# A change to a kernel

A Trainium2 kernel in raw Bass. Each change is traced through the code before it is run; then its result is given, and at the end why.

## The inputs

From the reference program:

~~~python
kernel_name = 'mk_gnn_resnorm_d2_gnn_r64_e0b596'
~~~

The reference program's inputs, by name, type and shape:

~~~text
x: float32 [100000, 32]
src: int32 [25000]
dst: int32 [25000]
edge_attr_16: float32 [25000, 16]
L0_gnn_drone_feat: float32 [64, 16]
L0_gnn_node_W: float32 [64, 32]
L0_gnn_node_b: float32 [64]
L0_gnn_drone_W: float32 [64, 16]
L0_gnn_drone_b: float32 [64]
L0_gnn_convW0: float32 [256, 64]
L0_gnn_att_src0: float32 [4, 64]
L0_gnn_att_dst0: float32 [4, 64]
L0_gnn_convb0: float32 [64]
L0_gnn_ln_g0: float32 [64]
L0_gnn_ln_b0: float32 [64]
L0_gnn_convW1: float32 [256, 64]
L0_gnn_att_src1: float32 [4, 64]
L0_gnn_att_dst1: float32 [4, 64]
L0_gnn_convb1: float32 [64]
L0_gnn_ln_g1: float32 [64]
L0_gnn_ln_b1: float32 [64]
L0_gnn_out_W: float32 [32, 64]
L0_gnn_out_b: float32 [32]
L1_gnn_W_bond: float32 [16, 1024]
L1_gnn_b_bond: float32 [1024]
L1_gnn_W_ih: float32 [96, 32]
L1_gnn_W_hh: float32 [96, 32]
L1_gnn_b_ih: float32 [96]
L1_gnn_b_hh: float32 [96]
~~~

## The kernel

This version passes the check below. Parts that the changes do not touch are left out, as marked.

~~~python
import numpy as np
import concourse.bass as bass
from concourse import mybir
from contextlib import ExitStack
F32 = mybir.dt.float32
I32 = mybir.dt.int32
ALU = mybir.AluOpType
ACT = mybir.ActivationFunctionType
AX = mybir.AxisListType
P = 128
N_NODES, N_EDGES = 100000, 25000
XF, HF, HEADS, BONDF, STEPS = 32, 64, 4, 16, 4
T = -(-N_EDGES // P)
# ... lines 14 to 17 left out
BT = 28
EB = T // BT
QB = BT // 4
# ... lines 21 to 24 left out
GRU0, DSTB = 19, -(-T * XF // 512)
# ... lines 26 to 36 left out
W_H0A, W_H0B = 0, P
W_XW = [2 * P, 2 * P + 512]
W_IH = W_XW[1] + 512
W_HH = W_IH + 3 * P
W_COL = W_HH + 3 * P
(C_NODEB, C_DRONEB, C_OUTB, C_BIHR, C_BIHZ, C_BIHN, C_BHHR, C_BHHZ, C_BHHN) = range(9)
# ... lines 43 to 48 stand in the diff
V_OB = V_OA + P
V_DW = V_OB + P
V_DF = V_DW + P
V_END = V_DF + 1
D_WC = [0, P]
D_OA, D_OB = 2 * P, 3 * P
D_RS, D_RD = [4 * P, 4 * P + 24], [4 * P + 48, 4 * P + 72]
D_C0 = 4 * P + 96
D_BC = [D_C0 + 1, D_C0 + 2]
# ... lines 58 to 61 left out
D_END = D_LC + 24
def build(nc, x, src, dst, attr, consts, weights, prep, bondw, sel, out):
    ctx = ExitStack()
    with ctx:
        def sem(name):
            return ctx.enter_context(nc.semaphore(name))
        def dram(name, shape, dt):
            return nc.dram_tensor(name, shape, dt, kind="Internal").ap()
        lists = dram("lists", (2, HEAD + P * SORT_T), F32)
        edge_tab = dram("edge_tab", (EP, PAY), F32)
        sort_s = dram("sort_s", (EP, PAY), F32)
        h1_tab = dram("h1_tab", (NROWS, HF), F32)
        x1_tab = dram("x1_tab", (NROWS, XF), F32)
        x1d_tab = dram("x1d_tab", (NP, XF), F32)
        outd = dram("outd", (P, T * XF), F32)
# ... lines 77 to 82 stand in the diff
        def sb(name, words):
            return ctx.enter_context(nc.sbuf_tensor(name, [P, words], F32))
        kc = sb("kc", K_END)
        wt = sb("wt", W_END)
        dv = sb("dv", D_END)
        r1 = sb("r1", T * HF)
        r2 = sb("r2", T * HF)
        r3 = sb("r3", 2 * QB * 512)
        stage = sb("stage", 2 * BT * HF)
        l12 = sb("l12", 12 * T)
        alpha = sb("alpha", 2 * T * HEADS)
        nst = sb("nst", PAY * T)
        small = sb("small", 23 * T + 5 * P + 300)
        ps = ctx.enter_context(nc.psum_tensor("ps", [P, 8, 512], F32))
        def k(c, n=P):
            return kc[:, c:c + n]
        ident = k(K_ID)
        def col(c):
            return wt[:, W_COL + c:W_COL + c + 1]
        def dcol(c):
            return dv[:, c:c + 1]
# ... lines 104 to 113 left out
        row_f, row_r, row_fn, row_rn, row_fs = (carve(P) for _ in range(5))
# ... lines 115 to 117 left out
        def barrier(eng, who, clear=()):
            ends[who] += 1
            eng.drain().then_inc(phase_ended, 1)
            if who == "sp":
                eng.wait_ge(phase_ended, 4 * ends[who])
                for s in clear:
                    eng.sem_clear(s)
                eng.sem_inc(phase_begins, 1)
            else:
                eng.wait_ge(phase_begins, ends[who])
        def phase_sems(phase, names):
            return [nc.alloc_semaphore(name=f"{phase}_{n}") for n in names.split()]
        def phase_over(sems):
            for s in sems:
                nc.release_semaphore(s)
# ... lines 133 to 154 left out
        prep_pe, prep_dve = sem("prep_pe"), sem("prep_dve")
# ... lines 156 to 162 left out
        h0t = r3[:, 2 * T:2 * T + 2 * P]
        pos_fill = alpha[:, 128:128 + NP // P].bitcast(I32)
        def prep_sp(sp):
            sp.dma_start(kc[:], consts).then_inc(ld, 16)
            sp.dma_start(wt[:], weights).then_inc(ld, 16)
# ... lines 168 to 176 left out
        def prep_dve_(dve):
            v = nc.vector
            v.memset(fill[:, 0:64], FAR).then_inc(sentinel_ready, 1)
# ... lines 180 to 197 stand in the diff
            v.tensor_tensor(dcol(D_C0), dcol(D_C0), col(C_DRONEB), ALU.add)
            for l in range(2):
                v.tensor_single_scalar(dv[:, D_WC[l]:D_WC[l] + P], ps[:, 1 + l, 0:P], 1.0 / HEADS, ALU.mult)
                v.tensor_copy(dv[:, D_RS[l]:D_RS[l] + 24], ps[:, 1 + l, 128:152])
                v.tensor_copy(dv[:, D_RD[l]:D_RD[l] + 24], ps[:, 1 + l, 152:176])
                v.tensor_copy(dcol(D_BC[l]), ps[:, 1 + l, 176:177])
            v.tensor_copy(dv[:, D_OA:D_OA + 2 * P], ps[:, 3, 0:2 * P])
            v.tensor_copy(h0t, ps[:, 4, 0:2 * P])
            v.tensor_tensor(k(K_J64), ident, k(K_C64), ALU.subtract)
            v.tensor_tensor(dv[:, D_J32:D_J32 + P], ident, k(K_C32), ALU.subtract)
            v.tensor_copy(dcol(D_OBC), ps[:, 3, 256:257])
            v.tensor_tensor(dcol(D_BR), col(C_BIHR), col(C_BHHR), ALU.add)
            v.tensor_tensor(dcol(D_BZ), col(C_BIHZ), col(C_BHHZ), ALU.add).then_inc(prep_dve, 1)
            dve.wait_ge(prep_dve, 3)
# ... lines 212 to 217 stand in the diff
            mm(ps[:, 0, 0:1], pw[:, V_DW:V_DW + P], pw[:, V_DF:V_DF + 1], start=True, stop=True)
            for l in range(2):
# ... lines 220 to 234 left out
            for h in range(2):
                w = nc.tensor.transpose(ps[:, 4, h * P:(h + 1) * P],
                                        wt[:, (W_H0A, W_H0B)[h]:(W_H0A, W_H0B)[h] + P], ident)
            w.then_inc(prep_pe, 1)
            pe.wait_ge(prep_dve, 3)
            for d, r in ((0, D_RS[0]), (1, D_RD[0])):
# ... lines 241 to 246 stand in the diff
        src_t, dst_t = r3[:, 0:T].bitcast(I32), r3[:, T:2 * T].bitcast(I32)
        pay_s = nst[:].rearrange("p (t c) -> p t c", c=PAY)
        pay_si = nst[:].bitcast(I32).rearrange("p (t c) -> p t c", c=PAY)
        W = 2 * SORT_T
        pair = [r3[:, 2 * T + i * W:2 * T + (i + 1) * W] for i in range(2)]
        turn_sign = r3[:, 2 * T + 2 * W:2 * T + 2 * W + 7 * P].rearrange("p (k c) -> p k c", k=7)
# ... lines 253 to 377 left out
        def tiles(regions, n, words):
            out, at_ = [], [[x_, 0] for x_ in regions]
            for _ in range(n):
                x_ = next(x_ for x_ in at_ if x_[0].shape[1] - x_[1] >= words)
# ... lines 382 to 395 left out
        def blk(ap, b):
            return ap[bass.ds(b, 1)].rearrange("o p f -> (o p) f")
# ... lines 398 to 542 left out
        def dense_dve(dve):
            v = nc.vector
            def scaled(at_, d, z, bias, rs, rooted, done):
                after(dve, rooted, at_, d)
                v.scalar_tensor_tensor(out=rs, in0=z, scalar=bias, in1=rs, op0=ALU.add, op1=ALU.mult).then_inc(done, 1)
            def shifted(at_, d, l, tn, scaled_, done):
                after(dve, scaled_, at_, d)
                v.tensor_scalar(tn, tn, col(C_G[l]), col(C_B[l]), ALU.mult, ALU.add).then_inc(done, 1)
            def added(at_, d, tn, h, new, shifted_, done):
                after(dve, shifted_, at_, d)
                v.scalar_tensor_tensor(out=new, in0=tn, scalar=0.0, in1=h, op0=ALU.max, op1=ALU.add).then_inc(done, 1)
            def body(at_):
# ... lines 555 to 576 left out
                if at_.has(-3):
                    scaled(at_, -3, ps[:, 6, :], dcol(D_OBC), rs4, n_r4, n_f4)
            dense_rounds(dve, body)
        def pairs(eng, first, n, body):
            if n - first > 1:
                with eng.Fori(first // 2, n // 2) as i:
                    body(2 * i, i, 2)
            if n % 2:
                body(n - 1, n // 2, 1)
        kt = r2[:, 7256:7256 + T]
        border = [r2[:, 7512 + P * i:7640 + P * i] for i in range(3)]
        nfl = [0]
        def flags_dve(dve, order):
            v = nc.vector
            def chain(ins):
                ins.then_inc(fl, 1)
# ... lines 593 to 637 left out
        def carry_dve(dve, ends, kk, row, op0, op1, first, reverse=False):
            v = nc.vector
            def chain(ins):
                ins.then_inc(tl_d, 1)
                ntl["d"] += 1
            chain(v.tensor_copy(end_c[:, 0:kk], ends))
            ntl["p"] += 1
            dve.wait_ge(tl_p, ntl["p"])
            if reverse:
                v.memset(lanes[0:kk, P:P + 1], first)
                chain(v.tensor_tensor_scan(lanes[0:kk, 0:P][:, ::-1], row[0:kk, :][:, ::-1],
                                           ps[0:kk, 6, 0:P][:, ::-1], first, op0, op1))
            else:
                v.memset(lanes[0:kk, 0:1], first)
                chain(v.tensor_tensor_scan(lanes[0:kk, 1:P + 1], row[0:kk, :], ps[0:kk, 6, 0:P], first,
                                           op0, op1))
            ntl["p"] += 1
            dve.wait_ge(tl_p, ntl["p"])
            chain(v.tensor_copy(carry[:, 0:kk], ps[:, 7, 0:kk]))
            dve.wait_ge(tl_d, ntl["d"])
        def carry_pe(pe, kk, reverse=False):
# ... lines 659 to 661 left out
            tr(ps[0:kk, 6, 0:P], end_c[:, 0:kk], ident).then_inc(tl_p, 1)
            ntl["pe_d"] += 1
            pe.wait_ge(tl_d, ntl["pe_d"])
# ... lines 665 to 672 stand in the diff
        stg = [stage[:, s * BT * HF:(s + 1) * BT * HF] for s in range(2)]
        ht = [r3[:, s * QB * 512:(s + 1) * QB * 512].rearrange("p (q h d c) -> p q h d c", q=QB, h=2, d=2)
              for s in range(2)]
        ht_flat = [r3[:, s * QB * 512:(s + 1) * QB * 512] for s in range(2)]
        xtb = [r2[:, s * QB * 256:(s + 1) * QB * 256] for s in range(2)]
        l12v = l12[:].rearrange("p (j t) -> p j t", j=12)
        alv = alpha[:].rearrange("p (t d h) -> p t d h", d=2, h=HEADS)
        def gat_logits0():
            sems = phase_sems("g0", "in0 in1 tr xt hm ht lg l12 free st off")
            s_in = sems[0:2]
            s_tr, s_xt, s_hm, s_ht, s_lg, s_l12, s_free, s_st, s_off = sems[2:]
            phase_over(sems)
            COUPLES = [(0, 2), (2, 2), (4, 2), (6, 1)]
            NC = len(COUPLES)
            def sp_(sp):
                def load(b, slot):
                    sp.dma_start(stg[slot].rearrange("p (d c) -> p d c", d=2),
                                 r1[:].rearrange("p (d c) -> p d c", d=2)[:, :, bass.ds(b * SB, SB)])\
                        .then_inc(s_in[slot], 16)
                def body(b, half, slot, ahead=True):
                    if ahead:
                        sp.wait_ge(s_tr, NC * b + 1)
                        sp.sem_inc(s_off, 1)
                        sp.wait_ge(x_in, b + 2)
# ... lines 697 to 703 stand in the diff
                sp.wait_ge(x_in, 1)
                sp.sem_inc(s_free, 2)
# ... lines 706 to 710 left out
            def pe_(pe):
                mm, tr = nc.tensor.matmul, nc.tensor.transpose
                def body(b, half, slot):
                    pe.wait_ge(s_in[slot], 16 * half + 16)
                    for c, (q0, nq) in enumerate(COUPLES):
                        w, g = NC * b + c, c % 2
                        pe.wait_ge(s_xt, w + 1)
                        for q in range(nq):
                            for d in range(2):
                                t = tr(ps[:, g, (2 * q + d) * P:(2 * q + d + 1) * P],
                                       stg[slot][:, d * SB + (q0 + q) * P:d * SB + (q0 + q + 1) * P], ident)
# ... lines 722 to 730 stand in the diff
                            pe.wait_ge(s_l12, b + 1)
                        for q in range(q0, q0 + nq):
                            for d in range(2):
                                m = mm(ps[:, 6 + slot, 48 * q:48 * q + 48],
                                       xtb[slot][:, q * 256 + d * P:q * 256 + (d + 1) * P],
                                       dv[:, D_XL[d]:D_XL[d] + 48], start=d == 0, stop=d == 1)
                    m.then_inc(s_lg, 1)
                loop(pe, EB, body)
            def act_(act):
                a = nc.scalar.activation
                def body(b, half, slot):
                    act.wait_ge(s_free, b + 1)
                    for c, (q0, nq) in enumerate(COUPLES):
                        w, g = NC * b + c, c % 2
# ... lines 745 to 752 stand in the diff
                loop(act, EB, body)
            def dve_(dve):
                def body(b, half, slot):
                    dve.wait_ge(s_lg, b + 1)
                    nc.vector.tensor_tensor(
                        l12v[:, :, bass.ds(b * BT, BT)], ps[:, 6 + slot, 0:12 * BT].rearrange("p (t j) -> p j t", j=12),
                        dv[:, D_LC:D_LC + 12].unsqueeze(2).broadcast_to([P, 12, BT]), ALU.add).then_inc(s_l12, 1)
                dve.sem_inc(s_l12, 2)
                loop(dve, EB, body)
            return sp_, pe_, act_, dve_, sems
        def gat_logits(l):
            sems = phase_sems(f"g{l}", "in0 in1 inh0 inh1 tr xt hm ht lg l12 free st off")
            s_in, s_inh = sems[0:2], sems[2:4]
            s_tr, s_xt, s_hm, s_ht, s_lg, s_l12, s_free, s_st, s_off = sems[4:]
            phase_over(sems)
            ahead_ht = 2 * l
            def sp_(sp):
                def load(b, slot):
                    if l == 0:
                        sp.dma_start(stg[slot].rearrange("p (d c) -> p d c", d=2),
# ... lines 773 to 779 stand in the diff
                                     ).then_inc(s_inh[slot], 16)
                def body(b, half, slot, ahead=True):
# ... lines 782 to 786 left out
                    sp.wait_ge(s_ht, QB * b + QB + ahead_ht)
                    sp.dma_start(blk(ht_dram[l], b), ht_flat[slot]).then_inc(s_st, 16)
                    if l == 0:
                        sp.dma_start(blk(xt_dram, b), xtb[slot]).then_inc(s_st, 16)
                    sp.wait_ge(s_st, (32 - 16 * l) * b + (32 - 16 * l))
# ... lines 792 to 799 left out
            def pe_(pe):
                mm, tr = nc.tensor.matmul, nc.tensor.transpose
                def body(b, half, slot):
                    pe.wait_ge(s_in[slot], 16 * half + 16)
                    if l == 1:
                        pe.wait_ge(s_inh[slot], 16 * half + 16)
                    def logits(q):
                        pe.wait_ge(s_ht, QB * b + q + 1 + ahead_ht)
                        for h in range(2):
                            o = ps[:, 4 + slot, (2 * q + h) * 24:(2 * q + h) * 24 + 24]
                            mm(o, ht[slot][:, q, h, 0, :], dv[:, D_RS[l]:D_RS[l] + 24], start=True, stop=False)
                            m = mm(o, ht[slot][:, q, h, 1, :], dv[:, D_RD[l]:D_RD[l] + 24],
                                   start=False, stop=True)
                        m.then_inc(s_lg, 1)
                    for q in range(QB):
                        pe.wait_ge((s_xt, s_ht)[l], QB * b + q + 1)
                        if l == 0:
                            tr(ps[:, q % 2, 0:P], stg[slot][:, q * P:(q + 1) * P], ident)
                            tr(ps[:, q % 2, P:2 * P], stg[slot][:, SB + q * P:SB + (q + 1) * P],
                               ident).then_inc(s_tr, 1)
                            pe.wait_ge(s_xt, QB * b + q + 3)
                            rhs = xtb[slot][:, q * 256:(q + 1) * 256]
                            mm(ps[:, 2 + q % 2, 0:256], wt[:, W_H0A:W_H0A + P], rhs, start=True, stop=True)
                            mm(ps[:, 2 + q % 2, 256:512], wt[:, W_H0B:W_H0B + P], rhs,
                               start=True, stop=True).then_inc(s_hm, 1)
                        else:
                            tr(ps[:, q % 2, 0:P], stg[slot][:, (2 * q) * P:(2 * q + 1) * P], ident)
                            tr(ps[:, q % 2, P:2 * P], stg[slot][:, (2 * q + 1) * P:(2 * q + 2) * P],
                               ident).then_inc(s_tr, 1)
                        if q:
                            logits(q - 1)
                    logits(QB - 1)
                loop(pe, EB, body)
            def act_(act):
                a = nc.scalar.activation
                def body(b, half, slot):
                    act.wait_ge(s_free, b + 1)
                    for q in range(QB):
                        act.wait_ge(s_tr, QB * b + q + 1)
                        if l == 0:
                            a(xtb[slot][:, q * 256:(q + 1) * 256], ps[:, q % 2, 0:256],
                              ACT.Identity).then_inc(s_xt, 1)
                            act.wait_ge(s_hm, QB * b + q + 1)
                            a(ht[slot][:, q].rearrange("p h d c -> p (h d c)"), ps[:, 2 + q % 2, :],
                              ACT.Identity, bias=dcol(D_C0)).then_inc(s_ht, 1)
                        else:
                            a(ht[slot][:, q, :, 0, :], ps[:, q % 2, 0:256].rearrange("p (h c) -> p h c", h=2),
                              ACT.Identity).then_inc(s_ht, 1)
                    act.wait_ge(s_lg, QB * b + QB)
                    a(l12v[:, :, bass.ds(b * BT, BT)],
                      ps[:, 4 + slot, 0:12 * BT].rearrange("p (t j) -> p j t", j=12),
                      ACT.Identity).then_inc(s_l12, 1)
                act.sem_inc((s_xt, s_ht)[l], 2)
                act.sem_inc(s_l12, 1)
                loop(act, EB, body)
# ... lines 855 to 857 left out
        def softmax_dve(dve, l):
# ... lines 859 to 870 left out
            e, sf, mf, mr, t0, t1, tot = nar
# ... lines 872 to 923 left out
        def softmax_act(act, l):
            e, sf, mf, mr, t0, t1, tot = nar
# ... lines 926 to 937 left out
        def gat_values(l):
            sems = phase_sems(f"v{l}", "in0 in1 mm pr y")
            s_in = sems[0:2]
            s_mm, s_pr, s_y = sems[2:]
            phase_over(sems)
            PB = 2 * QB
            def sp_(sp):
                def load(b, slot):
                    sp.dma_start(ht_flat[slot], blk(ht_dram[l], b)).then_inc(s_in[slot], 16)
                def body(b, half, slot):
                    sp.wait_ge(s_y, PB * b + 3)
# ... lines 949 to 953 left out
            def pe_(pe):
                mm = nc.tensor.matmul
                def body(b, half, slot):
                    pe.wait_ge(s_in[slot], 16 * half + 16)
                    for j in range(PB):
                        pe.wait_ge(s_pr, PB * b + j + 1)
                        for d in range(2):
                            for t in range(2):
                                rows = slice(HF * t, HF * t + HF)
                                m = mm(ps[:, 2 * (j % 2) + t, :].rearrange("p (f d h) -> p d f h", d=2, h=HEADS)[:, d],
                                       ht[slot][rows, j // 2, j % 2, d, :], wt[rows, W_XW[l]:W_XW[l] + 256],
                                       start=True, stop=True)
                        m.then_inc(s_mm, 1)
                loop(pe, EB, body)
            def dve_(dve):
                v = nc.vector
                def finish(b, j):
                    g = j % 2
                    dve.wait_ge(s_pr, PB * b + j + 3)
                    v.tensor_reduce(y64[:, :, bass.ds(b * BT + 2 * j, 2)].rearrange("p f t -> p t f"),
                                    prod[g].rearrange("p (t f u) -> p t f u", t=2, f=HF),
                                    AX.X, ALU.add).then_inc(s_y, 1)
                def body(b, half, slot):
                    for j in range(PB):
                        g = j % 2
                        dve.wait_ge(s_mm, PB * b + j + 1)
                        dve.wait_ge(s_y, PB * b + j + 1)
                        v.tensor_tensor(
                            prod[g].rearrange("p (t f u) -> p t f u", t=2, f=HF),
                            ps[:, 2 * g:2 * g + 2, :].rearrange("p t (f u) -> p t f u", f=HF),
                            alv[:, bass.ds(b * BT + 2 * j, 2), :, :].rearrange("p t d h -> p t (d h)")
                            .unsqueeze(2).broadcast_to([P, 2, HF, 2 * HEADS]),
                            ALU.mult).then_inc(s_pr, 1)
                        if j:
                            finish(b, j - 1)
                    finish(b, PB - 1)
                dve.sem_inc(s_pr, 2)
# ... lines 991 to 996 stand in the diff
            nc.vector.tensor_copy(steps.rearrange("p (i t) -> p i t", t=T),
# ... lines 998 to 1006 stand in the diff
        def gat_post(l):
            sems = phase_sems(f"p{l}", "in0 in1 xi0 xi1 so0 so1 tmp row tr ev c sq v ln ex f a h b eb x s4 v4 l4 e4 f4 tx xe")
            s_in, s_xi, s_so = sems[0:2], sems[2:4], sems[4:6]
            (s_tmp, s_row, s_tr, s_ev, s_c, s_sq, s_v, s_ln, s_ex, s_f, s_a, s_h, s_b, s_eb, s_x, s_s4, s_v4, s_l4,
# ... lines 1011 to 1016 stand in the diff
            (x0, x1_, psq4, prs4), _ = tiles([r2[:, T * XF:]], 4, 512)
            xin = [x0, x1_]
            def part(u):
                q0, nq = ((0, 4), (4, 3))[u % 2]
                return u // 2, q0, nq, u // 2 * BT + 4 * q0
            def flat(first, n):
                return ps[:, first:first + 2, :].rearrange("p k c -> p (k c)")[:, 0:n]
            def halves_of(n):
                return [(c, min(512, n - c)) for c in range(0, n, 512)]
            def after(eng, done, n):
                n = min(n, N)
                if n > 0:
                    eng.wait_ge(done, n)
            def sp_(sp):
                def load(u):
# ... lines 1032 to 1040 stand in the diff
                        after(sp, s_x, u - 1)
                        sp.dma_start(xin[u % 2][:, 0:nq * P].rearrange("p (q c) -> p q c", q=nq),
                                     xt_dram[b].rearrange("p (q d c) -> p q d c", q=QB, d=2)
                                     [:, q0:q0 + nq, 1, :]).then_inc(s_xi[u % 2], 16)
                load(0)
                load(1)
                for u in range(N):
                    if u + 2 < N:
                        load(u + 2)
                    if l == 0:
                        b, q0, nq, t0 = part(u)
# ... lines 1052 to 1056 left out
            def pe_(pe):
                mm, tr = nc.tensor.matmul, nc.tensor.transpose
                for i in range(N + 3):
                    if i < N:
                        nq = part(i)[2]
# ... lines 1062 to 1069 left out
                        t.then_inc(s_tr, 1)
# ... lines 1071 to 1080 left out
                    if l == 0 and 0 <= i - 2 < N:
                        nq = part(i - 2)[2]
# ... lines 1083 to 1088 left out
                    if l == 1 and 0 <= i - 3 < N:
                        nq = part(i - 3)[2]
# ... lines 1091 to 1096 left out
                    if l == 1 and 0 <= i - 2 < N:
                        nq = part(i - 2)[2]
# ... lines 1099 to 1113 left out
                    if l == 1 and 0 <= i - 2 < N:
# ... lines 1115 to 1117 left out
                        mm(ps[:, 4, 0:m], dv[:, D_J32:D_J32 + P], psq4[:, 0:m], start=True, stop=True).then_inc(s_v4, 1)
            def act_(act):
                a = nc.scalar.activation
                nc.scalar.preload_act_table_set("natural_log_exp_and_others")
                for i in range(N + 4):
                    if i < N:
                        n = part(i)[2] * 256
                        after(act, s_tr, i + 1)
                        a(pst[:, 0:n], flat(6, n), ACT.Identity).then_inc(s_ev, 1)
                    if 0 <= i - 1 < N:
                        n = part(i - 1)[2] * 256
                        after(act, s_v, i)
                        after(act, s_h, i - 1)
                        a(prs[:, 0:n], flat(4, n), ACT.Ln, bias=dcol(D_EPS)).then_inc(s_ln, 1)
                        after(act, s_ln, i)
                        a(prs[:, 0:n], prs[:, 0:n], ACT.Exp, scale=-0.5).then_inc(s_ex, 1)
# ... lines 1134 to 1140 stand in the diff
                    if l == 1 and 0 <= i - 3 < N:
                        b, q0, nq, t0 = part(i - 3)
                        after(act, s_tx, i - 2)
                        a(r2[:, t0 * XF:t0 * XF + nq * P], ps[:, 7, 0:nq * P], ACT.Identity).then_inc(s_xe, 1)
# ... lines 1145 to 1147 left out
                    if l == 1 and 0 <= i - 2 < N:
                        m = part(i - 2)[2] * P
                        after(act, s_x, i - 1)
                        a(psq4[:, 0:m], ps[:, 6, 0:m], ACT.Square, bias=dcol(D_OBC)).then_inc(s_s4, 1)
# ... lines 1152 to 1158 stand in the diff
                        a(prs4[:, 0:m], ps[:, 4, 0:m], ACT.Ln, bias=dcol(D_EPS)).then_inc(s_l4, 1)
                        after(act, s_l4, i - 1)
                        a(prs4[:, 0:m], prs4[:, 0:m], ACT.Exp, scale=-0.5).then_inc(s_e4, 1)
            def dve_(dve):
                v = nc.vector
                def sums(u):
                    b, q0, nq, t0 = part(u)
                    n, nt = nq * 256, 4 * nq
                    after(dve, s_row, u)
                    v.tensor_tensor(ptmp[:, 0:n].rearrange("p (t f) -> p t f", f=HF),
                                    pm[:, t0:t0 + nt].unsqueeze(2).broadcast_to([P, nt, HF]),
                                    carry[:, 0:HF].unsqueeze(1).broadcast_to([P, nt, HF]), ALU.mult).then_inc(s_tmp, 1)
# ... lines 1171 to 1177 stand in the diff
                    if i + 1 < N:
                        sums(i + 1)
# ... lines 1180 to 1186 stand in the diff
                            .then_inc(s_a, 1)
                        after(dve, s_a, i)
                        dve.wait_ge(s_in[g], 16 * ((i - 1) // 2) + 16)
# ... lines 1190 to 1202 left out
            return sp_, pe_, act_, dve_, sems
        def gate(w, g):
            return wt[:, w + g * P:w + (g + 1) * P]
        def gru_blocks(name, first_block, n_dense, n_blocks, regions):
# ... lines 1207 to 1211 left out
            gru_sems = phase_sems(name, "in0 in1 in2 tr x mr mn mz r z n u zh m h y c e sq v sd rs o st free")
# ... lines 1213 to 1215 left out
            phase_over(gru_sems)
# ... lines 1217 to 1269 left out
            def dgru_pe(pe):
                mm, tr = nc.tensor.matmul, nc.tensor.transpose
                def head(t, s):
# ... lines 1273 to 1277 left out
                    for j in range(4):
                        if edge is None:
                            rows = gxr[s][:, j * P:(j + 1) * P]
                        else:
                            c = min(edge + j * P, T * XF - P)
                            rows = r2[:, c:c + P]
                        x_ = tr(ps[:, 6, j * P:(j + 1) * P], rows, ident)
                    x_.then_inc(q_tr, 1)
                def centre(t, s):
# ... lines 1287 to 1289 left out
                    for j in range(4):
                        x_ = mm(ps[:, 7, j * P:(j + 1) * P], g_y[s][:, j * P:(j + 1) * P], k(K_C32),
                                start=True, stop=True)
                    x_.then_inc(q_c, 1)
                def phase(t, par):
                    n = slots(t)
                    first = isinstance(t, int) and t == 0
# ... lines 1297 to 1330 left out
            def dgru_act(act):
# ... lines 1332 to 1348 left out
                def phase(t, par):
                    n = slots(t)
                    first = isinstance(t, int) and t == 0
# ... lines 1352 to 1475 left out
        mg_mm, mg_v, mg_pr, mg_rd, mg_b = (sem(f"mg_{n}") for n in ("mm", "v", "pr", "rd", "b"))
# ... lines 1477 to 1587 left out
        def past(eng, done, n):
            if n > 0:
                eng.wait_ge(done, n)
# ... lines 1591 to 1596 left out
        s_mr, s_mz, s_mn, s_mi, s_r, s_z, s_n, s_t, s_u, s_d, s_e, s_h = (
            sem(f"s_{n}") for n in ("mr", "mz", "mn", "mi", "r", "z", "n", "t", "u", "d", "e", "h"))
# ... lines 1599 to 1802 left out
        def dst_act(act, m):
            s = ed
            a = nc.scalar.activation
            def gru(b, half, slot):
                def parts(p):
                    c, n = PARTS[p]
                    w = 2 * EB * m + 2 * b + p
                    def turned():
# ... lines 1811 to 1823 left out
        def dst_dve(dve, m):
            s = ed
            def gru(b, half, slot):
                def parts(p):
                    c, n = PARTS[p]
                    w = 2 * EB * m + 2 * b + p
                    def first():
# ... lines 1831 to 1913 left out
        def last_dve(dve):
            v = nc.vector
            for i in range(EB + 1):
# ... lines 1917 to 1949 left out
                if i < EB:
# ... lines 1951 to 1963 left out
                    for p, (c, n) in enumerate(PARTS):
                        h = hs[:, i * SB + c:i * SB + c + n]
                        dve.wait_ge(w_h, 2 * i + p + 1)
# ... lines 1967 to 1975 stand in the diff
        def _(sp):
            prep_sp(sp)
# ... lines 1978 to 1982 left out
            sp.sem_inc(dense_done, 1)
            barrier(sp, "sp", dense_sems)
# ... lines 1985 to 1991 stand in the diff
                if post is post0:
                    gru0[0](sp)
                    barrier(sp, "sp", gru0[-1])
# ... lines 1995 to 2008 left out
        def _(pe):
# ... lines 2010 to 2014 left out
            flags_pe(pe, 0)
            for l, (log, val, post) in enumerate(((log0, val0, post0), (log1, val1, post1))):
# ... lines 2017 to 2023 stand in the diff
                carry_pe(pe, HF)
                post[1](pe)
                barrier(pe, "pe")
                if l == 0:
                    pe.drain()
                    gru0[1](pe)
# ... lines 2030 to 2047 left out
        def _(act):
            barrier(act, "act")
            dense_act(act)
            barrier(act, "act")
            for l, (log, val, post) in enumerate(((log0, val0, post0), (log1, val1, post1))):
# ... lines 2053 to 2058 stand in the diff
                if l == 0:
                    act.drain()
                    gru0[2](act)
# ... lines 2062 to 2075 left out
        def _(dve):
# ... lines 2077 to 2082 left out
            for l, (log, val, post) in enumerate(((log0, val0, post0), (log1, val1, post1))):
# ... lines 2084 to 2086 left out
                softmax_dve(dve, l)
                val[2](dve)
                if l == 0:
# ... lines 2090 to 2097 stand in the diff
                    dve.drain()
                    gru0[3](dve)
                    barrier(dve, "dve")
            dve.drain()
            gru1[3](dve)
            barrier(dve, "dve")
            start_dve(dve)
# ... lines 2105 to 2111 stand in the diff
                    break
                src_dve(dve, m)
                dst_dve(dve, m)
                barrier(dve, "dve")
        @block.gpsimd
        def _(pool):
            def scatter(table, index, rows, done):
                for t in range(T):
                    nc.gpsimd.indirect_dma_start(table, bass.IndirectOffsetOnAxis(ap=index(t), axis=0),
                                                 rows(t), None).then_inc(done, 16)
            def gather(rows, table, index, done):
                for t in range(T):
                    nc.gpsimd.indirect_dma_start(rows(t), None, table,
                                                 bass.IndirectOffsetOnAxis(ap=index(t), axis=0)).then_inc(done, 16)
            def scatter_blocks(table, index, rows, done, before):
                for t in range(T):
                    if t % BT == 0:
                        pool.wait_ge(rows_ready, before + t // BT + 1)
                    nc.gpsimd.indirect_dma_start(table, bass.IndirectOffsetOnAxis(ap=index(t), axis=0),
                                                 rows(t), None).then_inc(done, 16)
            counts = [0, 0]
            def gather_blocks(parts, arrived, read=None, step=0):
                for t in range(T + 1):
                    if read is not None and t < T and t % BT == 0:
                        pool.wait_ge(read, 2 * (EB * step + t // BT) + 2)
# ... lines 2137 to 2142 left out
                    for rows, table, index in parts:
                        nc.gpsimd.indirect_dma_start(
                            rows(t), None, table, bass.IndirectOffsetOnAxis(ap=index(t), axis=0)
                        ).then_inc((got_even, got_odd)[t // BT % 2], 16)
# ... lines 2147 to 2211 left out
    def diag(block, n, rows=None, cols=None, places=None):
# ... lines 2213 to 2273 left out
~~~

## The check

Each version is built for the chip and then run in the instruction-level simulator with its race detector on. The run must end, and the outputs must be finite and agree with the reference within bounds. A version can fail by a data race, a semaphore race, a deadlock, NaN or inf, wrong values, a read of memory that it has not written, or a refusal by the build. The simulator fills memory that was never written with NaN and refuses most reads of bytes that still belong to an earlier tile.

## Change 1, to the kernel above

~~~diff
--- before.py
+++ after.py
@@ -43,6 +43,7 @@
 C_CONVB, C_G, C_B = [9, 12], [10, 13], [11, 14]
 N_COL = 15
 W_END = W_COL + N_COL
+W_VX, W_VB = W_XW[0], W_XW[0] + 64
 V_WH = [0, 4 * P]
 V_AS, V_AD1, V_AD2 = [8 * P, 8 * P + 96], [8 * P + 192, 8 * P + 288], [8 * P + 384, 8 * P + 480]
 V_OA = 8 * P + 576
@@ -77,6 +78,7 @@
         pos_tab = dram("pos_tab", (NROWS, 1), I32)
         agg_tab = dram("agg_tab", (EP + P, XF), F32)
         ht_dram = [dram(f"ht_dram{l}", (EB, P, QB * 512), F32) for l in range(2)]
+        h0d_dram = dram("h0d_dram", (EB, P, QB * 256), F32)
         h1d_dram = dram("h1d_dram", (EB, P, QB * 256), F32)
         xs_dram = dram("xs_dram", (P, T * XF), F32)
         xt_dram = dram("xt_dram", (EB, P, QB * 256), F32)
@@ -180,18 +182,16 @@
             v.memset(fill[:, 64:128], 0.0).then_inc(sentinel_ready, 1)
             v.memset(pos_fill, EP).then_inc(sentinel_ready, 1)
             v.memset(dcol(D_EPS), EPS)
-            turned = r3[:, 2 * T:2 * T + 512].rearrange("p (l f h) -> p l f h", l=2, h=HEADS)
+            turned = r3[:, 2 * T:2 * T + 256].rearrange("p (f h) -> p f h", h=HEADS)
             dve.wait_ge(ld, 48)
-            for l in range(2):
-                for t in range(2):
-                    rows = slice(HF * t, HF * t + HF)
-                    m = v.tensor_copy(turned[rows, l],
-                                      wt[rows, W_XW[l] + 256 * t:W_XW[l] + 256 * t + 256]
-                                      .rearrange("p (h f) -> p f h", h=HEADS))
+            for t in range(2):
+                rows = slice(HF * t, HF * t + HF)
+                m = v.tensor_copy(turned[rows],
+                                  wt[rows, W_XW[1] + 256 * t:W_XW[1] + 256 * t + 256]
+                                  .rearrange("p (h f) -> p f h", h=HEADS))
             m.then_inc(prep_dve, 1)
             dve.wait_ge(prep_dve, 1)
-            for l in range(2):
-                m = v.tensor_copy(wt[:, W_XW[l]:W_XW[l] + 256], turned[:, l].rearrange("p f h -> p (f h)"))
+            v.tensor_copy(wt[:, W_XW[1]:W_XW[1] + 256], turned.rearrange("p f h -> p (f h)"))
             dve.wait_ge(prep_pe, 1)
             v.tensor_tensor(dcol(D_C0), ps[:, 0, 0:1], col(C_NODEB), ALU.add).then_inc(prep_dve, 1)
             dve.wait_ge(prep_dve, 2)
@@ -212,6 +212,10 @@
             v.tensor_single_scalar(dcol(D_NBZ), dcol(D_BZ), -1.0, ALU.mult).then_inc(prep_dve, 1)
             dve.wait_ge(prep_pe, 2)
             v.tensor_copy(dv[:, D_XL[0]:D_XL[0] + 120], ps[:, 5, 0:120])
+            v.tensor_tensor(wt[:, W_VB:W_VB + 1], ps[:, 0, 8:9], dcol(D_BC[0]), ALU.add)
+            v.tensor_copy(wt[:, W_VX:W_VX + HF], ps[:, 6, 0:HF]).then_inc(prep_dve, 1)
+            dve.wait_ge(prep_dve, 4)
+            v.tensor_tensor(wt[:, W_VX:W_VX + HF], wt[:, W_VX:W_VX + HF], ps[:, 7, 0:HF], ALU.add)
         def prep_pe_(pe):
             mm = nc.tensor.matmul
             pe.wait_ge(ld, 48)
@@ -241,6 +245,12 @@
                 for h in range(2):
                     mm(ps[:, 5, 48 * d + 24 * h:48 * d + 24 * h + 24], h0t[:, h * P:(h + 1) * P], dv[:, r:r + 24],
                        start=True, stop=True)
+            for h in range(HEADS):
+                rows = slice(HF * (h % 2), HF * (h % 2) + HF)
+                first = W_XW[0] + 256 * (h % 2) + HF * h
+                mm(ps[:, 6 + h % 2, 0:HF], h0t[rows, h // 2 * P:h // 2 * P + P], wt[rows, first:first + HF],
+                   start=h < 2, stop=h >= 2)
+            mm(ps[:, 0, 8:9], dv[:, D_WC[0]:D_WC[0] + P], dcol(D_C0), start=True, stop=True)
             c0 = dcol(D_C0).broadcast_to([P, P])
             mm(ps[:, 5, 96:120], c0, dv[:, D_RS[0]:D_RS[0] + 24], start=True, stop=False)
             mm(ps[:, 5, 96:120], c0, dv[:, D_RD[0]:D_RD[0] + 24], start=False, stop=True).then_inc(prep_pe, 1)
@@ -665,8 +675,9 @@
             tr(ps[:, 7, 0:kk], lanes[0:kk, (1 if reverse else 0):(1 if reverse else 0) + P],
                ident[0:kk, 0:kk]).then_inc(tl_p, 1)
             ntl["pe_d"] += 1
-        y64 = r1[:].rearrange("p (f t) -> p f t", t=T)
-        rows64 = r2[:].rearrange("p (t f) -> p t f", f=HF)
+        y64_of = [x_[:].rearrange("p (f t) -> p f t", t=T) for x_ in (r2, r1)]
+        y64 = y64_of[1]
+        rows64 = r1[:].rearrange("p (t f) -> p t f", f=HF)
         xg = r1[:].rearrange("p (d t f) -> p d t f", d=2, f=XF)
         SB = BT * XF
         x1rows = r2[:, 0:T * XF].rearrange("p (t f) -> p t f", f=XF)
@@ -697,7 +708,7 @@
                         load(b + 1, 1 - slot)
                     sp.wait_ge(s_ht, NC * b + NC + 2)
                     sp.wait_ge(s_xt, NC * b + NC + 2)
-                    sp.dma_start(blk(ht_dram[0], b), ht_flat[slot]).then_inc(s_st, 16)
+                    sp.dma_start(blk(h0d_dram, b), ht_flat[slot][:, 0:QB * 256]).then_inc(s_st, 16)
                     sp.dma_start(blk(xt_dram, b), xtb[slot]).then_inc(s_st, 16)
                     sp.wait_ge(s_st, 32 * b + 32)
                     sp.sem_inc(s_free, 1)
@@ -722,9 +733,9 @@
                         t.then_inc(s_tr, 1)
                         pe.wait_ge(s_xt, w + 3)
                         pe.wait_ge(s_ht, w + 1)
-                        rhs = xtb[slot][:, q0 * 256:(q0 + nq) * 256]
+                        rhs = xtb[slot].rearrange("p (q d c) -> p q d c", q=QB, d=2)[:, q0:q0 + nq, 1, :]
                         for h in range(2):
-                            m = mm(ps[:, 2 + 2 * g + h, 0:nq * 256], wt[:, (W_H0A, W_H0B)[h]:(W_H0A, W_H0B)[h] + P],
+                            m = mm(ps[:, 2 + 2 * g + h, 0:nq * P], wt[:, (W_H0A, W_H0B)[h]:(W_H0A, W_H0B)[h] + P],
                                    rhs, start=True, stop=True)
                         m.then_inc(s_hm, 1)
                         if c == 0:
@@ -745,8 +756,8 @@
                         act.wait_ge(s_tr, w + 1)
                         a(xtb[slot][:, q0 * 256:(q0 + nq) * 256], ps[:, g, 0:nq * 256], ACT.Identity).then_inc(s_xt, 1)
                         act.wait_ge(s_hm, w + 1)
-                        a(ht[slot][:, q0:q0 + nq].rearrange("p q h d c -> p h q (d c)"),
-                          ps[:, 2 + 2 * g:4 + 2 * g, 0:nq * 256].rearrange("p h (q e) -> p h q e", q=nq),
+                        a(ht_flat[slot][:, q0 * 256:(q0 + nq) * 256].rearrange("p (q h c) -> p h q c", q=nq, h=2),
+                          ps[:, 2 + 2 * g:4 + 2 * g, 0:nq * P].rearrange("p h (q c) -> p h q c", q=nq),
                           ACT.Identity, bias=dcol(D_C0)).then_inc(s_ht, 1)
                 act.sem_inc(s_xt, 2)
                 act.sem_inc(s_ht, 2)
@@ -773,7 +784,7 @@
                                      r1[:].rearrange("p (d c) -> p d c", d=2)[:, :, bass.ds(b * SB, SB)])\
                             .then_inc(s_in[slot], 16)
                     else:
-                        sp.dma_start(stg[slot], r2[:, bass.ds(b * (BT * HF), BT * HF)])\
+                        sp.dma_start(stg[slot], r1[:, bass.ds(b * (BT * HF), BT * HF)])\
                             .then_inc(s_in[slot], 16)
                         sp.dma_start(ht[slot][:, :, :, 1, :],
                                      blk(h1d_dram, b).rearrange("p (q h c) -> p q h c", q=QB, h=2)
@@ -991,6 +1002,74 @@
                 dve.sem_inc(s_y, 2)
                 loop(dve, EB, body)
             return sp_, pe_, dve_, sems
+        def gat_values0():
+            sems = phase_sems("v0", "near far u tr ut mm y")
+            s_near, s_far, s_u, s_tr, s_ut, s_mm, s_y = sems
+            phase_over(sems)
+            SPANS = [(t, min(8, T - t)) for t in range(0, T, 8)]
+            G = len(SPANS)
+            mix, own, mix_t = ([r3[:, (2 * i + s) * 1024:(2 * i + s + 1) * 1024] for s in range(2)] for i in range(3))
+            def past(eng, done, n):
+                if n > 0:
+                    eng.wait_ge(done, n)
+            def pe_(pe):
+                mm, tr = nc.tensor.matmul, nc.tensor.transpose
+                def product(g):
+                    t0, n = SPANS[g]
+                    pe.wait_ge(s_ut, g + 1)
+                    past(pe, s_y, g - 1)
+                    for t in range(n):
+                        m = mm(ps[:, 4 + g % 2, t * HF:(t + 1) * HF], mix_t[g % 2][:, t * P:(t + 1) * P],
+                               wt[:, W_VX:W_VX + HF], start=True, stop=True)
+                    m.then_inc(s_mm, 1)
+                for g, (t0, n) in enumerate(SPANS):
+                    pe.wait_ge(s_u, g + 1)
+                    past(pe, s_ut, g - 1)
+                    for t in range(n):
+                        w = tr(ps[:, 2 * (g % 2) + t // 4, t % 4 * P:(t % 4 + 1) * P], mix[g % 2][:, t * P:(t + 1) * P],
+                               ident)
+                    w.then_inc(s_tr, 1)
+                    if g:
+                        product(g - 1)
+                product(G - 1)
+            def act_(act):
+                a = nc.scalar.activation
+                def rows(g):
+                    t0, n = SPANS[g]
+                    act.wait_ge(s_mm, g + 1)
+                    a(y64_of[0][:, :, t0:t0 + n].rearrange("p f t -> p t f"),
+                      ps[:, 4 + g % 2, 0:n * HF].rearrange("p (t f) -> p t f", f=HF), ACT.Identity).then_inc(s_y, 1)
+                for g, (t0, n) in enumerate(SPANS):
+                    act.wait_ge(s_tr, g + 1)
+                    past(act, s_mm, g - 1)
+                    a(mix_t[g % 2][:, 0:n * P],
+                      ps[:, 2 * (g % 2):2 * (g % 2) + 2, :].rearrange("p k c -> p (k c)")[:, 0:n * P],
+                      ACT.Identity).then_inc(s_ut, 1)
+                    if g:
+                        rows(g - 1)
+                rows(G - 1)
+            def dve_(dve):
+                v = nc.vector
+                def weighed(g, buf, d, done):
+                    t0, n = SPANS[g]
+                    v.tensor_tensor(buf[g % 2][:, 0:n * P].rearrange("p (t h f) -> p t h f", h=HEADS, f=XF),
+                                    xg[:, d, t0:t0 + n, :].unsqueeze(2).broadcast_to([P, n, HEADS, XF]),
+                                    alv[:, t0:t0 + n, d, :].unsqueeze(3).broadcast_to([P, n, HEADS, XF]),
+                                    ALU.mult).then_inc(done, 1)
+                weighed(0, mix, 0, s_near)
+                weighed(0, own, 1, s_far)
+                for g, (t0, n) in enumerate(SPANS):
+                    if g + 1 < G:
+                        past(dve, s_tr, g)
+                        weighed(g + 1, mix, 0, s_near)
+                    dve.wait_ge(s_near, g + 1)
+                    dve.wait_ge(s_far, g + 1)
+                    v.tensor_tensor(mix[g % 2][:, 0:n * P], mix[g % 2][:, 0:n * P], own[g % 2][:, 0:n * P],
+                                    ALU.add).then_inc(s_u, 1)
+                    if g + 1 < G:
+                        past(dve, s_u, g)
+                        weighed(g + 1, own, 1, s_far)
+            return pe_, act_, dve_, sems
         nscn = [0]
         steps = nst[:, 0:16 * T]
         def tile_flags(dve, flag):
@@ -998,9 +1077,9 @@
                                   flag.unsqueeze(1).broadcast_to([P, 16, T])).then_inc(sc, 1)
             nscn[0] += 1
             dve.wait_ge(sc, nscn[0])
-        def scan_y(dve, feats):
+        def scan_y(dve, feats, home):
             for i in range(feats // 16):
-                part = r1[:, i * 16 * T:(i + 1) * 16 * T]
+                part = home[:, i * 16 * T:(i + 1) * 16 * T]
                 nc.vector.tensor_tensor_scan(part, steps, part, 0.0, ALU.mult, ALU.add).then_inc(sc, 1)
                 nscn[0] += 1
             dve.wait_ge(sc, nscn[0])
@@ -1011,6 +1090,7 @@
              s_e4, s_f4, s_tx, s_xe) = sems[6:]
             phase_over(sems)
             N = 2 * EB
+            bias = (wt[:, W_VB:W_VB + 1], dcol(D_BC[1]))[l]
             bufs, _ = tiles([r3[:], stage[:]], 10, 1024)
             res, hout, row = bufs[0:2], bufs[2:4], bufs[4:6]
             pst, psq, prs, ptmp = bufs[6:10]
@@ -1032,9 +1112,8 @@
                     b, q0, nq, t0 = part(u)
                     after(sp, s_h, u - 1)
                     if l == 0:
-                        sp.dma_start(res[u % 2][:, 0:nq * 256].rearrange("p (q h c) -> p q h c", q=nq, h=2),
-                                     ht_dram[0][b].rearrange("p (q h d c) -> p q h d c", q=QB, h=2, d=2)
-                                     [:, q0:q0 + nq, :, 1, :]).then_inc(s_in[u % 2], 16)
+                        sp.dma_start(res[u % 2][:, 0:nq * 256], h0d_dram[b][:, q0 * 256:(q0 + nq) * 256])\
+                            .then_inc(s_in[u % 2], 16)
                     else:
                         sp.dma_start(res[u % 2][:, 0:nq * 256], h1d_dram[b][:, q0 * 256:(q0 + nq) * 256])\
                             .then_inc(s_in[u % 2], 16)
@@ -1134,7 +1213,7 @@
                     if l == 0 and 0 <= i - 2 < N:
                         b, q0, nq, t0 = part(i - 2)
                         after(act, s_b, i - 1)
-                        a(r2[:, t0 * HF:t0 * HF + nq * 256], flat(6, nq * 256), ACT.Identity).then_inc(s_eb, 1)
+                        a(r1[:, t0 * HF:t0 * HF + nq * 256], flat(6, nq * 256), ACT.Identity).then_inc(s_eb, 1)
                         if i % 2:
                             act.wait_ge(s_eb, i - 1)
                             act.sem_inc(rows_ready, 1)
@@ -1152,7 +1231,7 @@
                     if i < N:
                         n = part(i)[2] * 256
                         after(act, s_c, i + 1)
-                        a(psq[:, 0:n], flat(2 * (i % 2), n), ACT.Square, bias=dcol(D_BC[l])).then_inc(s_sq, 1)
+                        a(psq[:, 0:n], flat(2 * (i % 2), n), ACT.Square, bias=bias).then_inc(s_sq, 1)
                     if l == 1 and 0 <= i - 2 < N:
                         m = part(i - 2)[2] * P
                         after(act, s_v4, i - 1)
@@ -1171,7 +1250,7 @@
                     after(dve, s_tmp, u + 1)
                     after(dve, s_tr, u - 1)
                     v.tensor_tensor(row[u % 2][:, 0:n].rearrange("p (t f) -> p t f", f=HF),
-                                    y64[:, :, t0:t0 + nt].rearrange("p f t -> p t f"),
+                                    y64_of[l][:, :, t0:t0 + nt].rearrange("p f t -> p t f"),
                                     ptmp[:, 0:n].rearrange("p (t f) -> p t f", f=HF), ALU.add).then_inc(s_row, 1)
                 sums(0)
                 for i in range(N + 2):
@@ -1180,7 +1259,7 @@
                     if 0 <= i - 1 < N:
                         n, g = part(i - 1)[2] * 256, (i - 1) % 2
                         after(dve, s_ex, i)
-                        v.scalar_tensor_tensor(out=prs[:, 0:n], in0=flat(2 * g, n), scalar=dcol(D_BC[l]),
+                        v.scalar_tensor_tensor(out=prs[:, 0:n], in0=flat(2 * g, n), scalar=bias,
                                                in1=prs[:, 0:n], op0=ALU.add, op1=ALU.mult).then_inc(s_f, 1)
                         after(dve, s_f, i)
                         v.tensor_scalar(prs[:, 0:n], prs[:, 0:n], col(C_G[l]), col(C_B[l]), ALU.mult, ALU.add)\
@@ -1967,9 +2046,9 @@
                         past(dve, w_c, 2 * i + p - 1)
                         v.tensor_tensor(l_y[p], x1s[:, i * SB + c:i * SB + c + n], h, ALU.add).then_inc(w_y, 1)
         log0, log1 = gat_logits0(), gat_logits(1)
-        val0, val1 = gat_values(0), gat_values(1)
+        val0, val1 = gat_values0(), gat_values(1)
         post0, post1 = gat_post(0), gat_post(1)
-        gru0 = gru_blocks("qa", 0, GRU0, GRU0, [r1[:], stage[:], alpha[:]])
+        gru0 = gru_blocks("qa", 0, GRU0, GRU0, [r2[:], stage[:], alpha[:]])
         gru1 = gru_blocks("qb", GRU0, DB - GRU0, DB - GRU0 + DSTB, [r3[:], r2[:, T * XF:], stage[:], alpha[:]])
         block = ctx.enter_context(nc.Block())
         @block.sync
@@ -1985,7 +2064,8 @@
             for log, val, post in ((log0, val0, post0), (log1, val1, post1)):
                 log[0](sp)
                 barrier(sp, "sp", log[-1])
-                val[0](sp)
+                if val is val1:
+                    val[0](sp)
                 barrier(sp, "sp", val[-1])
                 post[0](sp)
                 barrier(sp, "sp", post[-1])
@@ -2017,7 +2097,7 @@
                 log[1](pe)
                 barrier(pe, "pe")
                 softmax_pe(pe, l)
-                val[1](pe)
+                val[l](pe)
                 if l == 0:
                     flags_pe(pe, 1)
                 barrier(pe, "pe")
@@ -2053,6 +2133,8 @@
                 log[2](act)
                 barrier(act, "act")
                 softmax_act(act, l)
+                if l == 0:
+                    val[1](act)
                 barrier(act, "act")
                 post[2](act)
                 barrier(act, "act")
@@ -2090,8 +2172,8 @@
                     flags_dve(dve, 1)
                 tile_flags(dve, ns_f)
                 barrier(dve, "dve")
-                scan_y(dve, HF)
-                carry_dve(dve, y64[:, :, T - 1], HF, row_f, ALU.mult, ALU.add, 0.0)
+                scan_y(dve, HF, (r2, r1)[l])
+                carry_dve(dve, y64_of[l][:, :, T - 1], HF, row_f, ALU.mult, ALU.add, 0.0)
                 post[3](dve)
                 barrier(dve, "dve")
                 if l == 0:
@@ -2105,7 +2187,7 @@
             barrier(dve, "dve")
             for m in range(STEPS):
                 tile_flags(dve, ns_fs)
-                scan_y(dve, XF)
+                scan_y(dve, XF, r1)
                 carry_dve(dve, y32[:, :, T - 1], XF, row_fs, ALU.mult, ALU.add, 0.0)
                 if m == STEPS - 1:
                     last_dve(dve)
~~~

### Trace

1. Hunks in order.
- Names: `W_VX = W_XW[0]` and `W_VB = W_XW[0] + 64`. New DRAM tensor `h0d_dram`, EB x P x QB*256.
- Prep DVE: only layer 1's `W_XW` is turned. At the end it adds three writes to `wt`, one increment of `prep_dve` and one wait for 4.
- Prep PE: four K=64 matmuls into banks 6 and 7, and one matmul into bank 0 column 8.
- `y64_of` = (r2, r1); `rows64` moves to r1.
- `gat_logits0`: hidden rows only for d=1, stored to `h0d_dram`.
- `gat_logits(1)`: loads from r1.
- New `gat_values0`: r3 buffers, banks 0-5, seven semaphores.
- `scan_y` takes `home`. `gat_post` uses `bias`, `h0d_dram`, r1 rows and `y64_of[l]`.
- `gru0` gets r2 in place of r1. The engine streams call `val` with new indices.

2. Prep PE operands. For h=0..3 the rows are 0:64, 64:128, 0:64, 64:128, and the columns `first` are W_XW[0] + 0, 320, 128, 448. The removed turning used `W_XW[l] + 256 * t` with (h f) inside, so each slice is head h of half t. Layer 0's columns are no longer turned, so those bytes are still as loaded. Do two row tiles meet in one bank? h=0,2 (rows 0:64) go to bank 6 and h=1,3 to bank 7, so each bank sees one row tile. The flags start at h<2 and stop at h>=2: one start per bank. This closes.

3. Bank 0 column 8. `ps[:, 0, 0:1]` was consumed by the DVE before `prep_dve` reached 2, and the PE waits for 3. `D_WC[0]` and `D_C0` are both written before the third increment. The later start in bank 0 clears written bits, but nothing there still accumulates. The last PE increment raises `prep_pe` to 2, after all these matmuls in program order, and matmuls complete in order per the Trainium skill's TensorE page. The DVE reads their results in banks 0, 6 and 7 only after `dve.wait_ge(prep_pe, 2)`. This closes.

4. DVE overwriting `wt[:, W_VX:W_VX + HF]` while the PE reads head 0's columns 0:64: the PE read belongs to a matmul before `prep_pe` 2, so it is finished. Column 64 (`W_VB`) is read by none of these matmuls. Closes.

5. The new DVE tail reads its own output. `v.tensor_copy(wt[:, W_VX:W_VX + HF], ps[:, 6, 0:HF]).then_inc(prep_dve, 1)` is followed by `dve.wait_ge(prep_dve, 4)`, and then a `tensor_tensor` with in0 `wt[:, W_VX:W_VX + HF]`. Does 4 mean that the copy has finished? Counting the increments: `m.then_inc(prep_dve, 1)` gives 1. The `D_C0` add gives 2. The `D_BZ` add gives 3, which `dve.wait_ge(prep_dve, 3)` meets. The `D_NBZ` line, a context line of the hunk, carries `.then_inc(prep_dve, 1)` and gives 4. The copy is therefore the fifth.

6. Could some other line make the count differ? Every DVE line of prep from 180 to 217 is printed, and the PE raises only `prep_pe` in the printed lines; an extra increment elsewhere would make 4 still weaker. So `wait_ge(prep_dve, 4)` is already true from `D_NBZ`, three instructions before the copy. Between the copy's write and the add's read of the same 64 columns nothing waits.

7. Does the in-order queue cover it? The Trainium skill's VectorE page says that the DRAIN does not make a same-engine read-after-write safe and that a semaphore is needed. The add is the next DVE instruction, so no other DVE op intervenes, and it also rewrites those bytes. The older code is built to this rule: 1 before the turned copy is read back, 2 before `D_C0` is reread, 3 before `D_BZ` is reread. The pair is unordered on every schedule.

8. `gat_values0` buffers: `mix`, `own`, `mix_t` take 6*1024 = 6144 of r3's 2*7*512 = 7168 words. Spans: T=196 gives 24 of 8 and one of 4, so G=25. First trip g=0: near=1, far=1, then u=1. The PE transposes into banks 0-1; ACT copies (ut=1); product into bank 4; `s_mm`=1; ACT writes y. At g=2 the PE rewrites banks 0-1 after `past(pe, s_ut, 1)`, so they have been read. `mix_t[0]` is rewritten after `s_mm` >= 1; bank 4 after `s_y` >= 1. The last product g=24 waits ut=25 and y>=23. No cycle appears.

9. DVE reuse there: `weighed(g + 1, mix...)` waits `s_tr` >= g, so the slot's transposes of span g-1 are done. `own` at g+1 waits `s_u` >= g, which is the add of span g-1, its last reader. Broadcast shapes are [P, n, 4, 32] on both sides. This closes.

10. r2 as the new home of layer 0's y. ACT writes all 64*196 = 12544 words of r2 in this phase. After `val[2](dve)` the DVE runs `flags_dve(dve, 1)` in the same phase, and beside that function stand `kt = r2[:, 7256:7256 + T]` and `border` at r2 7512 up. If order 1 uses them, they collide with y. The body, lines 593 to 637, is left out, so this stays a suspicion only.

11. Streams: `val0` is (pe, act, dve, sems). `val[l](pe)` picks index 0 then 1, `val[1](act)` runs only at l=0, `val[2](dve)` fits both, and SP skips layer 0. `barrier(..., val[-1])` clears the semaphores. In `gat_logits0` the hidden output is 2*128 words per q, nq*256 in order (q h c), matching the `h0d_dram` reads `q0 * 256:(q0 + nq) * 256`. Closes.

12. Weighing: the certain fault is in prep, before any later phase: the add reads `wt[:, W_VX:...]` behind a wait that the earlier `D_NBZ` increment already meets. The race detector should report it as two unordered accesses to SBUF. The possible r2 overlap would be the same kind and comes later. The forecast is a data race.

Verdict before the run: it fails with a data race (chance of passing: 6 in 100).

### Result

The version failed with a data race.

~~~text
RaceCondition: Single-core race (core 0)
READ(wt) without proper synchronization with prior op WRITE(wt) which is DVE instruction #28, but this READ is only synchronized with DVE instructions through #25.
Prior Instruction I-14232 : DVE TensorCopy out=[dt.float32@wt_set+256:[[2063, 128], [1, 64]]] in=[dt.float32@ps_set+3072:[[4096, 128], [1, 64]]]  update:S[prep_dve]++1
Current Instruction I-14234 : DVE TensorTensor wait:S[prep_dve]>=4 out=[dt.float32@wt_set+256:[[2063, 128], [1, 64]]] in=[dt.float32@wt_set+256:[[2063, 128], [1, 64]], dt.float32@ps_set+3584:[[4096, 128], [1, 64]]] op=AluOpType.add 
~~~

## Trying a fix

Step 5 found it. The message's WRITE is DVE instruction #28, I-14232, the copy of `ps` bank 6 into `wt` at 256. The READ is I-14234, whose wait for 4 covers only #25. The copy raises `prep_dve` to 5, so the wait has to ask for 5.

~~~diff
--- before.py
+++ after.py
@@ -215,5 +215,5 @@
             v.tensor_tensor(wt[:, W_VB:W_VB + 1], ps[:, 0, 8:9], dcol(D_BC[0]), ALU.add)
             v.tensor_copy(wt[:, W_VX:W_VX + HF], ps[:, 6, 0:HF]).then_inc(prep_dve, 1)
-            dve.wait_ge(prep_dve, 4)
+            dve.wait_ge(prep_dve, 5)
             v.tensor_tensor(wt[:, W_VX:W_VX + HF], wt[:, W_VX:W_VX + HF], ps[:, 7, 0:HF], ALU.add)
         def prep_pe_(pe):
~~~

Five increments precede the wait: turned copy, `D_C0`, `D_BZ`, `D_NBZ` and the `W_VX` copy. Thus 5 can be reached and only with the copy finished; the PE's wait for 3 is unaffected. The remaining risk is step 10: layer 0's y now fills r2, where `kt` and `border` lie, and `flags_dve(dve, 1)` may use them in the same phase. Its body is left out, so a second race there is a substantial possibility. Chance of passing: 58 in 100.

The patched version failed with a data race.

~~~text
RaceCondition: Single-core race (core 0)
WRITE(r2) without proper synchronization with prior op WRITE(r2) which is Activation instruction #638, but this WRITE is only synchronized with Activation instructions through #637.
Prior Instruction I-9941 : ACT Activation wait:S[v0_mm]>=20 out=[dt.float32@r2_set+152:[[12544, 128], [1, 8], [196, 64]]] in=[dt.float32@ps_set+2560:[[4096, 128], [1, 512]], 0, 1, 0] func=ActivationFunctionType.Identity  update:S[v0_y]++1
Current Instruction I-15553 : DVE TensorTensor wait:S[fl]>=26 out=[dt.float32@r2_set+7256:[[12544, 128], [1, 196]]] in=[dt.float32@small_set+3531:[[5448, 128], [1, 196]], dt.float32@small_set+3532:[[5448, 128], [1, 196]]] op=AluOpType.is_equal  update:S[fl]++1
~~~

### A second try, on top of the first

The first fault is gone: `wt` no longer appears, and the race of step 10 now shows. ACT's I-9941 (#638) is the store of `gat_values0`. With stride 196 it covers all of r2's 12544 words. DVE's I-15553 writes 196 words at r2 7256, which is `kt`, synchronized only through #637. `flags_dve(dve, 1)` follows `val[2](dve)`, and no DVE wait covers that store; a wait alone would still let `kt` destroy y. The change's `y64_of` put layer 0's y there. `kt` and `border` need words free of y. In r3, `gat_values0` ends at 6 * 1024 = 6144 of 7168. `flags_dve(dve, 0)` likely runs beside `gat_logits0`, whose second hidden slot now ends at 3584 + 1792 = 5376. Both can therefore lie from 6144 up, `border` moving too because y covers it.

~~~diff
--- before.py
+++ after.py
@@ -594,6 +594,6 @@
             if n % 2:
                 body(n - 1, n // 2, 1)
-        kt = r2[:, 7256:7256 + T]
-        border = [r2[:, 7512 + P * i:7640 + P * i] for i in range(3)]
+        kt = r3[:, 6144:6144 + T]
+        border = [r3[:, 6400 + P * i:6528 + P * i] for i in range(3)]
         nfl = [0]
         def flags_dve(dve, order):
~~~

`kt` fills r3 6144 to 6340 and `border` 6400 to 6784, inside 7168 and clear of both printed users, so y in r2 stays whole. `gat_post` reuses r3 only behind a barrier. The risk lies in left-out code: the phase of the order 0 flags is inferred, and other scratch or the PSUM banks of the order 1 flags may meet `gat_values0`. Passing is more likely than not. Chance of passing: 72 in 100.

The patched version passed the check.

The run confirms both edits: the wait for 5 closes the prep race, and moving `kt` and `border` keeps y whole. The patch cures both faults and gives up no part of the change. One reading is wrong: "it covers all of r2's 12544 words" holds for the 25 stores together, while I-9941 writes only 8 x 64 words. The phase of the order 0 flags rests partly on left-out lines: the printed PE stream has `flags_pe(pe, 0)` with no barrier before layer 0's `log[1](pe)`, but the DVE's call and the body of `flags_dve` are not printed. Moving `border` was not tested alone, and the patched version was not run on a chip.

## Why change 1 failed

The first fault is decided by the Trainium skill's VectorE page: the DRAIN does not make a same-engine read-after-write safe. There a copy that read the tail of what the previous op had just written saw stale columns. Here the add directly follows the copy, so a chip could likewise add bank 7 to the old weights in the tail columns (not run). Before the change no add read `W_VX` back.

The second fault follows another rule: scratch may share words with an array only while that array holds nothing that is still needed, and the array may be written only after the scratch's last use. Layer 0's y is needed until `scan_y` and `gat_post` have read it. Before the change it lay in r1, so the flags of order 1 could use r2. A DVE wait for the stores of y would have removed the report and left y overwritten. The patch gives the scratch separate words. Holding the first store of y until the flags are done would also keep y whole, if the flags are moved ahead of `gat_values0` on the DVE and the PE and the scratch is dead by then; the left-out body does not let that be checked.

The trace in hindsight. The forecast of a data race was right, and steps 5 to 7 decided it. "three instructions before the copy" matches the message's count. Step 10 held its doubt open because the body of `flags_dve` is left out; the second run confirmed it for `kt`. For `border` it remains likely, since no message names it. Step 12's "would be the same kind and comes later" held in that both are data races, but the second is write against write, and putting the flags after y's stores would not cure it. The patched version has neither race.

To carry over. When a same-engine read-back is added behind an existing counting semaphore, recount every earlier increment, context lines included, and check that the wait's value can be reached only once the producing write has finished. When an array moves to another buffer, look for every scratch view of that buffer that is used while the array is live.
